# A change to a kernel

A Trainium2 kernel in raw Bass. Each change is traced through the code before it is run; then its result is given, and at the end why.

## The inputs

From the reference program:

~~~python
kernel_name = 'mk_perceiver_d2_seqx_r4_64f019'
~~~

The reference program's inputs, by name, type and shape:

~~~text
x: float32 [16, 64, 256]
ctx_1024: float32 [16, 256, 256]
mask_BxS2_ik0: int32 [16, 256]
L0_xattn_ln_l_w: float32 [256]
L0_xattn_ln_l_b: float32 [256]
L0_xattn_ln_c_w: float32 [256]
L0_xattn_ln_c_b: float32 [256]
L0_xattn_Wq: float32 [256, 1024]
L0_xattn_Wkv: float32 [256, 2048]
L0_xattn_Wo: float32 [1024, 256]
L0_xattn_bo: float32 [256]
L0_attn_wq: float32 [256, 64]
L0_attn_bq: float32 [64]
L0_attn_wqc: float32 [64, 128]
L0_attn_bqc: float32 [128]
L0_attn_wqr: float32 [256, 128]
L0_attn_bqr: float32 [128]
L0_attn_wkv: float32 [256, 64]
L0_attn_bkv: float32 [64]
L0_attn_wkr: float32 [256, 128]
L0_attn_bkr: float32 [128]
L0_attn_wkc: float32 [64, 128]
L0_attn_bkc: float32 [128]
L0_attn_wv: float32 [64, 256]
L0_attn_bv: float32 [256]
L0_attn_wo: float32 [256, 256]
L0_attn_bo: float32 [256]
L0_ffn_ln1_g: float32 [256]
L0_ffn_ln1_b: float32 [256]
L0_ffn_ln2_g: float32 [256]
L0_ffn_ln2_b: float32 [256]
L0_ffn_Wq: float32 [256, 256]
L0_ffn_Wk: float32 [256, 256]
L0_ffn_Wv: float32 [256, 256]
L0_ffn_Wo: float32 [256, 256]
L0_ffn_Wg: float32 [256, 8]
L0_ffn_W1: float32 [8, 256, 1024]
L0_ffn_b1: float32 [8, 1024]
L0_ffn_W2: float32 [8, 1024, 256]
L0_ffn_b2: float32 [8, 256]
L1_xattn_Wq: float32 [256, 256]
L1_xattn_bq: float32 [256]
L1_xattn_Wk: float32 [256, 256]
L1_xattn_bk: float32 [256]
L1_xattn_Wv: float32 [256, 256]
L1_xattn_bv: float32 [256]
L1_xattn_Wo: float32 [256, 256]
L1_xattn_bo: float32 [256]
L1_attn_W_Q: float32 [256, 256]
L1_attn_W_K: float32 [256, 256]
L1_attn_W_V: float32 [256, 256]
L1_attn_W_O: float32 [256, 256]
L1_ffn_k0: bool [512, 1024]
L1_ffn_k1: bool [1024, 1024]
L1_ffn_k2: bool [1024, 256]
L1_ffn_s0: float32 []
L1_ffn_s1: float32 []
L1_ffn_s2: float32 []
~~~

## The kernel

This version passes the check below. Parts that the changes do not touch are left out, as marked.

~~~python
from contextlib import ExitStack
import numpy as np
import concourse.bass as bass
from concourse import mybir
F32 = mybir.dt.float32
F32R = mybir.dt.float32r
BF16 = mybir.dt.bfloat16
U8 = mybir.dt.uint8
U32 = mybir.dt.uint32
I32 = mybir.dt.int32
ALU = mybir.AluOpType
ACT = mybir.ActivationFunctionType
AX_X = mybir.AxisListType.X
P = 128
B, N, D, S = 16, 64, 256, 256
T = B * N // P
KD = D // P
H = 16
INNER = 1024
E, F = 8, 1024
FT = F // P
# ... lines 22 to 25 left out
COLS = {}
# ... lines 27 to 31 left out
def build(nc, a, out, upto=9):
    with ExitStack() as ctx:
        at = [(nc.sbuf_base + 31) // 32 * 32]
        def sb(name, shape, dt=F32):
            size = int(np.prod(shape[1:])) * (1 if dt == U8 else 2 if dt == BF16 else 4)
            here = at[0]
            at[0] += (size + 31) // 32 * 32
            assert at[0] <= nc.sbuf_usable_end, (name, at[0])
            return nc.alloc_sbuf_tensor_at(name, shape, dt, offset=here)
        def sem(name):
            return ctx.enter_context(nc.semaphore(name))
        ps = ctx.enter_context(nc.psum_tensor("ps", [P, 8, 512], F32))
# ... lines 44 to 61 left out
        ln_ve = sb("ln_ve", [P, 5])
# ... lines 63 to 68 stand in the diff
        mark = at[0]
# ... lines 70 to 73 left out
            g["lat"] = sb(tag + "lat", [P, D])
# ... lines 75 to 84 left out
            g["rinv"] = sb(tag + "rinv", [P, 2, 4])
            g["nmax"] = sb(tag + "nmax", [P, 2, 4])
            return g
        X0 = cross_buffers("x0", 8, INNER)
# ... lines 89 to 94 left out
        hT = sb("hT", [P, KD, P])
        qT = sb("qT", [P, KD, P])
        kTs = sb("kTs", [P, KD, P])
        cqkvT = sb("cqkvT", [P, P])
# ... lines 99 to 103 left out
        vbd = [sb(f"vbd{i}", [P, 2, 8, 2, 16]) for i in range(2)]
# ... lines 105 to 109 left out
        ffw0 = sb("ffw0", [P, KD, F], F32R)
        ffw1 = sb("ffw1", [P, FT, F], F32R)
        ffw2 = sb("ffw2", [P, FT, D], F32R)
        ffraw = sb("ffraw", [P, 2, 2, F], U8)
# ... lines 114 to 133 left out
        X1 = cross_buffers("x1", KD, D, h1_at)
# ... lines 135 to 142 left out
        ld = {k: sem("ld_" + k) for k in ("x", "const", "x0w", "mla", "sq0", "sq1", "xw", "pad", "wg", "b2")}
# ... lines 144 to 146 left out
        setup = sem("setup")
# ... lines 148 to 154 stand in the diff
            with e.Fori(0, T // 2 - 1) as i:
                for s in range(2):
# ... lines 157 to 162 stand in the diff
                last = nc.vector.bn_stats(ln_st[:, i, :], src)
            last.then_inc(ln_stats, 1)
            dve.wait_ge(ln_stats, idx + 1)
            dve.sem_inc(dve_go, 1)
            for i in range(len(srcs)):
                last = nc.vector.bn_aggr(ln_mv[:, i, :], ln_st[:, i, :])
            last.then_inc(ln_aggr, 1)
        def ln_rstd_pool(pool, k, idx):
            pool.wait_ge(ln_aggr, idx + 1)
            nc.gpsimd.tensor_tensor(ln_ve[:, 0:k], ln_mv[:, 0:k, 1], eps[:, 0:k], ALU.add).then_inc(ln_eps, 1)
            pool.wait_ge(ln_eps, idx + 1)
            nc.gpsimd.tensor_tensor(ln_rs[:, 0:k], ln_ve[:, 0:k], neghalf[:, 0:k], ALU.pow).then_inc(ln_rstd, 1)
        def ln_apply(dve, srcs, dsts, idx):
            dve.wait_ge(ln_rstd, idx + 1)
# ... lines 177 to 182 stand in the diff
                fill_done0 = sem(f"x{l}_fill_done0")
# ... lines 184 to 201 left out
                y_done = sem(f"x{l}_y_done")
# ... lines 203 to 209 stand in the diff
            c.first = {k: c.fills.index(k) for k in ("cT", "lat", "k", "v", "q")}
            c.kg = 8 if l == 0 else KD
            c.fill_done, c.fill_free = (c.fill_done0, c.fill_done1), (c.fill_free0, c.fill_free1)
# ... lines 213 to 220 stand in the diff
                kind, i, bank, m = c.fills[j], j - c.first[c.fills[j]], j % 2, c.per * t + j // 2
# ... lines 222 to 231 stand in the diff
                    for tok in range(4):
                        last = nc.tensor.transpose(dst[:, tok * P:tok * P + P], src[:, tok, i * P:i * P + P], ident)
                elif kind == "lat":
                    last = nc.tensor.transpose(dst[:, 0:P], g["lat"][:, i * P:i * P + P], ident)
# ... lines 236 to 278 left out
            def pad2(t, b):
                one = padneg[:, bass.ds(2 * t + b, 1), :]
# ... lines 281 to 290 left out
            def values(t, s, un):
# ... lines 292 to 297 left out
                for j in range(4):
                    p = 4 * hf + j
                    for kt in range(2):
                        if l == 0:
                            dst, w = ps[:, XV, j * P:j * P + P], g["v"][s][:, 2 * b + kt, p * P:p * P + P]
                        else:
                            dst, w = ps[32 * j:32 * j + 32, XV, 0:P], g["v"][s][:, 2 * b + kt, p * 32:p * 32 + 32]
                        last = nc.tensor.matmul(dst, w, g["pT"][un % 2][:, 2 * j + kt, :], start=(kt == 0), stop=(kt == 1))
                last.then_inc(c.pv_done, 1)
            def project(t):
                pe.wait_ge(c.y_free, t + 1)
                pe.wait_ge(c.pv_free, 4 * t + 5)
                for k in range(c.kg):
                    last = nc.tensor.matmul(ps[:, XY, 0:D], g["attT"][:, k, :], g["wo"][:, k, :], start=(k == 0), stop=(k == c.kg - 1))
                last.then_inc(c.y_done, 1)
# ... lines 313 to 318 left out
            def step(t, s, nxt):
# ... lines 320 to 331 left out
        def evacuate(eng, c, t, s, j):
            g, l = c.g, c.l
            kind, i, bank, m = c.fills[j], j - c.first[c.fills[j]], j % 2, c.per * t + j // 2
            src = ps[:, XF[bank], :]
# ... lines 336 to 365 left out
        def act_cross(act, c):
            g, l = c.g, c.l
            def exps(t, un):
                n, slot = 4 * t + un, un % 2
                act.wait_ge(c.clip_done, n + 1)
                for j in range(4):
# ... lines 372 to 374 left out
                    else:
                        if j == 0:
                            act.wait_ge(c.p_free, n + 1)
                        last = nc.scalar.activation(g["p"][slot][:, j, :], ps[:, XS + j // 2, (j % 2) * S:(j % 2) * S + S], ACT.Exp,
                                                    bias=g["nmax"][:, slot, j:j + 1], scale=0.25, accum_out=g["sum"][:, slot, j:j + 1])
# ... lines 380 to 391 left out
            def step(t, s, nxt):
# ... lines 393 to 403 left out
                    move_pT(t, un)
# ... lines 405 to 411 stand in the diff
                    srcs = [g["cin"][:, s, k, :] for k in range(4)] + [xt]
# ... lines 413 to 429 stand in the diff
                        for bank in range(2):
                            dve.wait_ge(c.fill_free[bank], c.per * t + c.first["k"] // 2 + 1)
# ... lines 432 to 458 left out
            def pick(t, un):
# ... lines 460 to 467 left out
                else:
                    nc.vector.tensor_scalar(g["pv0"][:, :], ps[:, XV, 0:N], par_of[:, 0:1], vec("xbv", hf), ALU.mult, ALU.add).then_inc(c.pv0_done, 1)
# ... lines 470 to 481 stand in the diff
                for s in range(2):
# ... lines 483 to 496 left out
            def step(t, s, nxt, more):
                for un in range(4):
# ... lines 499 to 514 left out
                    if more and un < 3:
                        if un == 1:
# ... lines 517 to 536 stand in the diff
                nc.gpsimd.tensor_tensor(g["p"][slot][:, :, :], g["p"][slot][:, :, :],
                                        g["rinv"][:, slot, :].rearrange("p (j o) -> p j o", o=1).broadcast_to((P, 4, S)),
                                        ALU.mult).then_inc(c.norm_done, 1)
# ... lines 540 to 544 left out
            with pool.Fori(0, T // 2 - 1) as i:
                for s in range(2):
                    t = 2 * i + s
                    scale_p(t, 1)
                    norm(t + 2, 0)
                    scale_p(t, 2)
# ... lines 551 to 560 stand in the diff
            lat_ps = sem("sa_lat_ps")
            lat = sem("sa_lat")
# ... lines 563 to 565 left out
            rope = sem("sa_rope")
# ... lines 567 to 573 stand in the diff
            max = sem("sa_max")
# ... lines 575 to 577 left out
            rinv = sem("sa_rinv")
            norm = sem("sa_norm")
# ... lines 580 to 584 left out
            y_free = sem("sa_y_free")
# ... lines 586 to 602 stand in the diff
                    last.then_inc(SA.lat_ps, 1)
# ... lines 604 to 608 left out
                    pe.wait_ge(SA.lat, g + 1)
# ... lines 610 to 634 stand in the diff
                pe.wait_ge(SA.kbd, g + 1)
# ... lines 636 to 643 left out
            def probs_T(t):
                g = g0 + t
                pe.wait_ge(SA.norm, g + 1)
                for j in range(8):
                    last = nc.tensor.transpose(ps[:, 5 + j // 4, (j % 4) * P:(j % 4) * P + P],
                                               pr[:, 2 * j:2 * j + 2, :].rearrange("p h n -> p (h n)"), ident)
                last.then_inc(SA.pT_ps, 1)
            def values(t, s):
                g = g0 + t
                pe.wait_ge(SA.pT, g + 1)
                pe.wait_ge(SA.vbd, g + 2)
                pe.wait_ge(SA.y_free, g + 1)
                for j in range(8):
                    for b in range(2):
                        last = nc.tensor.matmul(ps[32 * (j % 4):32 * (j % 4) + 32, 7, (j // 4) * P + 64 * b:(j // 4) * P + 64 * b + 64],
                                                vbd[s][:, b, j, :, :].rearrange("p a d -> p (a d)"), prT[:, j, 64 * b:64 * b + 64],
                                                start=True, stop=True, skip_group_check=True)
                last.then_inc(SA.att_ps, 1)
# ... lines 662 to 667 left out
                last.then_inc(SA.y_ps, 1)
# ... lines 669 to 687 stand in the diff
                act.wait_ge(SA.hT_ps, g0 + t + 1)
                if L == 1:
                    for k in range(KD):
                        last = nc.scalar.activation(hT[:, k, :], ps[:, 0, k * P:k * P + P], ACT.Identity, bias=vec("ln1_b", k), scale=vec("ln1_g", k))
# ... lines 692 to 710 stand in the diff
                nc.scalar.activation(pr[:, :, :], pr[:, :, :], ACT.Exp, scale=0.25).then_inc(SA.exp, 1)
            def probs_T(t):
                act.wait_ge(SA.pT_ps, g0 + t + 1)
# ... lines 714 to 746 stand in the diff
                cos, sin = cst[:, C_COS:C_COS + P], cst[:, C_SIN:C_SIN + P]
                for i, (bias, tab) in enumerate((("bqr", cos), ("bqs", sin), ("bkr", cos), ("bks", sin))):
                    last = nc.vector.scalar_tensor_tensor(rope[:, i, :], ps[:, 2, i * P:i * P + P], vec(bias), tab, ALU.add, ALU.mult)
                last.then_inc(SA.roped0, 1)
                dve.wait_ge(SA.roped0, g + 1)
# ... lines 752 to 759 stand in the diff
                last.then_inc(SA.vbd, 1)
            def spread_k(t):
# ... lines 762 to 768 stand in the diff
                        last = nc.vector.tensor_tensor(kbd[:, hf, b, :, :], src.rearrange("p (o n) -> p o n", o=1).broadcast_to((P, 8, N)),
                                                       head_of.rearrange("p (h o) -> p h o", o=1).broadcast_to((P, 8, N)), ALU.mult)
                last.then_inc(SA.kbd, 1)
            def softmax_a(t):
                g = g0 + t
                sc = ps[:, 3:5, :].rearrange("p a (h n) -> p (a h) n", n=N)
                dve.wait_ge(SA.s_ps, g + 1)
                nc.vector.tensor_reduce(smax[:, :], sc, AX_X, ALU.max).then_inc(SA.max, 1)
                dve.wait_ge(SA.max, g + 1)
                nc.vector.tensor_tensor(pr[:, :, :], sc, smax[:, :].rearrange("p (h o) -> p h o", o=1).broadcast_to((P, H, N)),
                                        ALU.subtract).then_inc(SA.sub, 1)
            def softmax_b(t):
                g = g0 + t
                dve.wait_ge(SA.exp, g + 1)
                nc.vector.tensor_reduce(ssum[:, :], pr[:, :, :], AX_X, ALU.add).then_inc(SA.sum, 1)
                dve.wait_ge(SA.sum, g + 1)
                nc.vector.reciprocal(srinv[:, :], ssum[:, :]).then_inc(SA.rinv, 1)
            def attention(t):
                dve.wait_ge(SA.att_ps, g0 + t + 1)
                if L == 0:
                    for k in range(KD):
                        last = nc.vector.tensor_scalar(sattT[:, k, :], ps[:, 7, k * P:k * P + P], vec("bv0", k), None, ALU.add)
# ... lines 791 to 797 stand in the diff
                dve.wait_ge(SA.y_ps, g + 1)
                first = ut if L == 1 else xt
                nc.vector.tensor_tensor(first, ps[:, 7, 256:512], first, ALU.add).then_inc(SA.y_free, 1)
                dve.wait_ge(SA.y_free, g + 2)
                if L == 0:
                    nc.vector.tensor_tensor(xt, xt, rows[:, 1, :], ALU.add).then_inc(SA.x_done, 1)
                elif L == 1:
# ... lines 805 to 867 stand in the diff
            router_ps = sem("mo_router_ps")
# ... lines 869 to 881 left out
            w1_free = sem("mo_w1_free")
# ... lines 883 to 891 stand in the diff
                last.then_inc(MO.mT_ps, 1)
            tiles(pe, lambda t, s, nxt: rows_T(t, s))
# ... lines 894 to 929 left out
            def step(e, s, nxt):
                hidden(e, s, 1)
                outputs(e, s, 0)
                if nxt:
                    hidden(e + 1, 1 - s, 0)
                outputs(e, s, 1)
            tiles(pe, step)
        def act_moe(act):
            act.sem_inc(MO.mT, 2)
            act.sem_inc(MO.w1_free, 4)
            def rows_T(t, s, nxt):
                act.wait_ge(MO.mT_ps, t + 1)
                act.sem_inc(act_go, 1)
                for k in range(KD):
                    last = nc.scalar.activation(mT[:, k, bass.ds(t * P, P)], ps[:, s, k * P:k * P + P], ACT.Identity,
                                                bias=vec("ln2_b", k), scale=vec("ln2_g", k))
                last.then_inc(MO.mT, 1)
# ... lines 947 to 954 left out
            def hidden(e, s, c):
                for f in range(FT):
                    act.wait_ge(MO.w1_ps, 16 * e + 8 * c + f + 1)
                    act.sem_inc(act_go, 1)
                    nc.scalar.activation(h1[c][:, f, :], ps[:, f % 4, :], ACT.Gelu_apprx_tanh,
                                         bias=col[:, bass.ds(e * FT + (COLS["b1"][0] + f), 1)]).then_inc(MO.w1_free, 1)
            def step(e, s, nxt):
                for c in range(2):
# ... lines 963 to 973 stand in the diff
                if nxt:
# ... lines 975 to 1016 left out
            dve.sem_inc(MO.w2_free, 4)
            def step(e, s, nxt):
                for c in range(2):
                    for i in range(4):
                        n = 8 * e + 4 * c + i
                        dve.wait_ge(MO.w2_ps, n + 1)
# ... lines 1023 to 1033 stand in the diff
            xT_hi = sem("ff_xT_hi")
# ... lines 1035 to 1042 left out
        PIECES = [("w0", 0), ("w0", 1), ("w1", 0), ("w1", 1), ("w1", 2), ("w1", 3), ("w2", 0)]
        def pool_ff_weights(pool):
            for n, (w, i) in enumerate(PIECES):
# ... lines 1046 to 1049 left out
                if w == "w1":
                    last = nc.gpsimd.tensor_scalar(ffw1[:, 2 * i:2 * i + 2, :], raw[:, :, :], 2.0, -1.0, ALU.mult, ALU.add)
# ... lines 1052 to 1071 stand in the diff
                    last.then_inc(FF.xT_ps, 1)
# ... lines 1073 to 1092 left out
        def act_ff(act):
            act.sem_inc(FF.r_free, 4)
            act.wait_ge(FF.scale, 2)
            with act.Fori(0, 2) as c:
# ... lines 1097 to 1099 left out
                for layer in range(2):
                    for f in range(FT):
                        n = 16 * c + 8 * layer + f
                        act.wait_ge(FF.r_ps, n + 1)
# ... lines 1104 to 1110 stand in the diff
                dve.sem_inc(k, v)
            dve.wait_ge(SA.y_free, 3 * T + 1)
# ... lines 1113 to 1122 stand in the diff
                for layer, dst in enumerate((f0, f1)):
                    for f in range(FT):
                        n = 16 * c + 8 * layer + f
                        dve.wait_ge(FF.r_free, n + 5)
                        nc.vector.tensor_copy(dst[0][:, f, :], fh[f % 2][:, :]).then_inc(FF.hi, 1)
                        dve.wait_ge(FF.hi, n + 1)
                        nc.vector.tensor_tensor(dst[1][:, f, :], fh[f % 2][:, :], dst[0][:, f, :].bitcast(F32), ALU.subtract).then_inc(FF.split, 1)
                        dve.wait_ge(FF.split, n + 1)
                        dve.sem_inc(FF.h_free, 1)
                for i in range(4):
# ... lines 1133 to 1140 stand in the diff
                sp.dma_start(dst, src).then_inc(s, 16)
            def weight(name):
                return a[name].rearrange("(k p) n -> p k n", p=P)
            def ctx_tile(l, t, s):
                sp.dma_start((X0, X1)[l]["cin"][:, s, :, :], y_at[bass.ds(t, 1), :, :, :].rearrange("o p k d -> p (o k) d")).then_inc(ld_ctx[l][s], 16)
            def expert(e, s):
                sp.dma_start(ew1[s][:, :, :], a["L0_ffn_W1"][bass.ds(e, 1), :, :].rearrange("o (k p) n -> p (o k) n", p=P)).then_inc(ld_e[s], 16)
                sp.dma_start(ew2[s][:, :, :], a["L0_ffn_W2"][bass.ds(e, 1), :, :].rearrange("o (k p) n -> p (o k) n", p=P)).then_inc(ld_e[s], 16)
# ... lines 1149 to 1161 left out
            sp.wait_ge(pool_setup, 4)
# ... lines 1163 to 1168 left out
            for i, w in enumerate("QKVO"):
# ... lines 1170 to 1176 stand in the diff
            sp.wait_ge(pool_setup, 6)
            whole(b2[0:E, :], a["L0_ffn_b2"], ld["b2"])
            for i, w in enumerate(("Wq", "Wk", "Wv", "Wo")):
                whole(xw[:, :, i, :], weight("L1_xattn_" + w), ld["xw"])
# ... lines 1181 to 1187 stand in the diff
                elif w == "w1":
                    whole(ffraw[:, n % 2, :, :], weight("L1_ffn_k1")[:, 2 * i:2 * i + 2, :], ld_ff[n % 2])
                else:
                    whole(ffraw[:, n % 2, :, :].rearrange("p a n -> p (a n)").rearrange("p (k d) -> p k d", d=D), weight("L1_ffn_k2"), ld_ff[n % 2])
            if upto >= 2:
                with sp.Fori(0, E // 2 - 1) as i:
                    for s in range(2):
                        sp.wait_ge(MO.w2_ps, 8 * (2 * i + s) + 8)
# ... lines 1196 to 1206 left out
            if upto >= 5:
                for c in range(2):
                    sp.wait_ge(FF.y_free, 4 * c + 6)
                    sp.dma_start(out_v[:, 4 * c:4 * c + 4, :], x[:, 4 * c:4 * c + 4, :]).then_inc(stored, 16)
            else:
                s_, v_ = [(X[0].x_done, T), (SA.x_done, T), (MO.w2_free, 8 * E + 4), (X[1].x_done, T), (SA.y_free, 3 * T + 1)][upto]
                sp.wait_ge(s_, v_)
                sp.dma_start(out_v[:, 0:4, :], x[:, 0:4, :]).then_inc(stored, 16)
                sp.dma_start(out_v[:, 4:8, :], x[:, 4:8, :]).then_inc(stored, 16)
            if upto < 5:
                for k, v in (("b2", 16), ("xw", 64), ("wg", 16), ("sq0", 64), ("sq1", 64), ("mla", 160)):
                    sp.wait_ge(ld[k], v)
# ... lines 1219 to 1226 stand in the diff
            nc.gpsimd.memset(eps[:, :], EPS).then_inc(pool_setup, 1)
# ... lines 1228 to 1232 left out
            pool.wait_ge(X[0].x_done, T)
            nc.gpsimd.memset(b2[:, :], 0.0).then_inc(pool_setup, 1)
            pool.wait_ge(ld["pad"], 16)
            nc.gpsimd.tensor_scalar(padneg[0:1, :, :], maskrow[0:1, :, :], 0.0, NEG, ALU.is_equal, ALU.mult).then_inc(pool_setup, 1)
            nc.gpsimd.memset(gate[:, :, :], 0.0).then_inc(pool_setup, 1)
            if upto >= 1:
                pool_self(pool, 0)
            if upto >= 2:
                pool_self(pool, 1)
                pool_moe(pool)
            pool_ff_weights(pool)
            if upto >= 3:
# ... lines 1245 to 1252 stand in the diff
            act_cross(act, X[0])
# ... lines 1254 to 1344 left out
~~~

## The check

Each version is built for the chip and then run in the instruction-level simulator with its race detector on. The run must end, and the outputs must be finite and agree with the reference within bounds. A version can fail by a data race, a semaphore race, a deadlock, NaN or inf, wrong values, a read of memory that it has not written, or a refusal by the build. The simulator fills memory that was never written with NaN and refuses most reads of bytes that still belong to an earlier tile.

## Change 1, to the kernel above

~~~diff
--- before.py
+++ after.py
@@ -63,6 +63,12 @@
         ln_rs = sb("ln_rs", [P, 5])
         neghalf = sb("neghalf", [P, 5])
         eps = sb("eps", [P, 5])
+        rn_st = sb("rn_st", [P, 6])
+        rn_cur = sb("rn_cur", [P, 2, 2])
+        rn_tmp = sb("rn_tmp", [P, 2, 4])
+        rn_mean = sb("rn_mean", [P, T])
+        rn_rs = sb("rn_rs", [P, T])
+        rn_rs2 = sb("rn_rs2", [P, T])
         def vec(name, i=0):
             at0, _ = COLS[name]
             return col[:, at0 + i:at0 + i + 1]
@@ -148,7 +154,8 @@
         pool_setup = sem("pool_setup")
         ln_stats, ln_aggr, ln_eps, ln_rstd = (sem(k) for k in ("ln_stats", "ln_aggr", "ln_eps", "ln_rstd"))
         ln_done = sem("ln_done")
-        dve_go, act_go = sem("dve_go"), sem("act_go")
+        dve_go, act_go, pool_go = sem("dve_go"), sem("act_go"), sem("pool_go")
+        rn_stats, rn_aggr, rn_eps, rn_twice, rn_rstd, rn_done = (sem(k) for k in ("rn_stats", "rn_aggr", "rn_eps", "rn_twice", "rn_rstd", "rn_done"))
         stored = sem("stored")
         block = ctx.enter_context(nc.Block())
         def tiles(e, step):
@@ -157,6 +164,12 @@
                     step(2 * i + s, s, True)
             step(T - 2, 0, True)
             step(T - 1, 1, False)
+        def tiles2(e, step):
+            with e.Fori(0, T // 2 - 1) as i:
+                for s in range(2):
+                    step(2 * i + s, s, True, True)
+            step(T - 2, 0, True, False)
+            step(T - 1, 1, False, False)
         def ln_statistics(dve, srcs, idx):
             dve.sem_inc(dve_go, 1)
             for i, src in enumerate(srcs):
@@ -177,6 +190,39 @@
             for i, (src, dst) in enumerate(zip(srcs, dsts)):
                 last = nc.vector.tensor_scalar(dst, src, ln_mv[:, i, 0:1], ln_rs[:, i:i + 1], ALU.subtract, ALU.mult)
             last.then_inc(ln_done, 1)
+        ROW_BASE = {k: i * T for i, k in enumerate(("mla", "ffn", "moe", "x1", "attn", "mlp"))}
+        def row_statistics(dve, src, s, idx):
+            dve.wait_ge(rn_rstd, idx + 1)
+            dve.sem_inc(dve_go, 1)
+            nc.vector.bn_stats(rn_st[:, :], src).then_inc(rn_stats, 1)
+            dve.wait_ge(rn_stats, idx + 1)
+            dve.sem_inc(dve_go, 1)
+            nc.vector.bn_aggr(rn_cur[:, s, :], rn_st[:, :]).then_inc(rn_aggr, 1)
+        def row_rstd(pool, t, s, phase):
+            idx = ROW_BASE[phase] + t
+            var, one, tmp = rn_cur[:, s, 1:2], bass.ds(t, 1), rn_tmp[:, s, :]
+            pool.wait_ge(rn_aggr, idx + 1)
+            nc.gpsimd.tensor_tensor(tmp[:, 0:1], var, eps[:, 0:1], ALU.add).then_inc(rn_eps, 1)
+            nc.gpsimd.tensor_copy(rn_mean[:, one], rn_cur[:, s, 0:1])
+            pool.wait_ge(rn_eps, idx + 1)
+            if phase != "ffn":
+                pool.sem_inc(pool_go, 1)
+                nc.gpsimd.tensor_tensor(rn_rs[:, one], tmp[:, 0:1], neghalf[:, 0:1], ALU.pow).then_inc(rn_rstd, 1)
+                return
+            rs, v2, rs2 = tmp[:, 1:2], tmp[:, 2:3], tmp[:, 3:4]
+            for i, (dst, p, q, op) in enumerate(((rs, tmp[:, 0:1], neghalf[:, 0:1], ALU.pow), (v2, var, rs, ALU.mult), (v2, v2, rs, ALU.mult),
+                                                 (v2, v2, eps[:, 0:1], ALU.add), (rs2, v2, neghalf[:, 0:1], ALU.pow))):
+                nc.gpsimd.tensor_tensor(dst, p, q, op).then_inc(rn_twice, 1)
+                pool.wait_ge(rn_twice, 5 * t + i + 1)
+            pool.sem_inc(pool_go, 1)
+            nc.gpsimd.tensor_copy(rn_rs[:, one], rs)
+            nc.gpsimd.tensor_tensor(rn_rs2[:, one], rs2, rs, ALU.mult).then_inc(rn_rstd, 1)
+        def row_apply(dve, t, src, dsts, phase):
+            idx, one = ROW_BASE[phase] + t, bass.ds(t, 1)
+            dve.wait_ge(rn_rstd, idx + 3)
+            for dst, rs in zip(dsts, (rn_rs, rn_rs2)):
+                last = nc.vector.tensor_scalar(dst, src, rn_mean[:, one], rs[:, one], ALU.subtract, ALU.mult)
+            last.then_inc(rn_done, 1)
         XS, XF, XT, XV, XY = 0, (2, 3), (4, 5), 6, 7
         def cross(l):
             class c:
@@ -203,7 +249,7 @@
                 y_free = sem(f"x{l}_y_free")
                 x_done = sem(f"x{l}_x_done")
                 q_spread = sem(f"x{l}_q_spread")
-            c.l, c.g = l, (X0, X1)[l]
+            c.l, c.g, c.next = l, (X0, X1)[l], ("mla", "attn")[l]
             c.fills = ["cT"] * 2 + ["lat"] * 2 + ["q"] * 2 + (["k"] * 8 + ["v"] * 8 if l == 0 else ["k"] * 2 + ["v"] * 2)
             c.groups = ((0, 8), (8, 12), (12, 16), (16, 22)) if l == 0 else ((0, 6), (6, 7), (7, 8), (8, 10))
             c.per = len(c.fills) // 2
@@ -213,8 +259,6 @@
             c.pT_done, c.pT_free = (c.pT_done0, c.pT_done1), (c.pT_free0, c.pT_free1)
             return c
         X = [cross(0), cross(1)]
-        LN_BASE = {"x0": 0, "mla": 2 * T, "ffn": 3 * T, "moe": 5 * T, "x1": 6 * T, "attn": 7 * T, "mlp": 8 * T}
-        LN_COUNT = 9 * T
         def pe_cross(pe, c):
             g, l = c.g, c.l
             def fill(t, s, j):
@@ -222,10 +266,10 @@
                 dst = ps[:, XF[bank], :]
                 if j == 0:
                     if l == 0:
-                        pe.wait_ge(ln_done, LN_BASE["x0"] + 2 * t + 2)
+                        pe.wait_ge(ln_done, 2 * t + 2)
                     else:
                         pe.wait_ge(ld_ctx[1][s], 8 * (t - s) + 16)
-                        pe.wait_ge(ln_done, LN_BASE["x1"] + t + 1)
+                        pe.wait_ge(rn_done, ROW_BASE["x1"] + t + 1)
                 pe.wait_ge(c.fill_free[bank], m + 1)
                 if kind == "cT":
                     src = g["cn"] if l == 0 else g["cin"][:, s]
@@ -405,7 +449,6 @@
             tiles(act, step)
         def dve_cross(dve, c):
             g, l = c.g, c.l
-            base = LN_BASE["x0" if l == 0 else "x1"]
             def norm(t, s, part):
                 xt = x[:, bass.ds(t, 1), :].rearrange("p a d -> p (a d)")
                 if l == 0:
@@ -413,17 +456,15 @@
                     dsts = [g["cn"][:, k, :] for k in range(4)] + [g["lat"][:, :]]
                     if part == 0:
                         dve.wait_ge(ld_ctx[0][s], 8 * (t - s) + 16)
-                        ln_statistics(dve, srcs, base + 2 * t)
+                        ln_statistics(dve, srcs, 2 * t)
                     elif part == 1:
-                        ln_apply(dve, srcs, dsts, base + 2 * t)
-                        dve.wait_ge(ln_done, base + 2 * t + 1)
-                        ln_statistics(dve, [g["lat"][:, :]], base + 2 * t + 1)
+                        ln_apply(dve, srcs, dsts, 2 * t)
+                        dve.wait_ge(ln_done, 2 * t + 1)
+                        ln_statistics(dve, [g["lat"][:, :]], 2 * t + 1)
                     else:
-                        ln_apply(dve, [g["lat"][:, :]], [g["lat"][:, :]], base + 2 * t + 1)
-                elif part == 0:
-                    ln_statistics(dve, [xt], base + t)
+                        ln_apply(dve, [g["lat"][:, :]], [g["lat"][:, :]], 2 * t + 1)
                 elif part == 1:
-                    ln_apply(dve, [xt], [g["lat"][:, :]], base + t)
+                    row_apply(dve, t, xt, [g["lat"][:, :]], "x1")
             def spread_q(t, s):
                 for i in range(KD):
                     if i == 0:
@@ -470,12 +511,16 @@
                     dve.wait_ge(c.pv0_done, n + 1)
                     last = nc.vector.scalar_tensor_tensor(g["attT"][:, hf, cols], ps[:, XV, N:2 * N], par_of[:, 1:2], g["pv0"][:, :], ALU.mult, ALU.add)
                 last.then_inc(c.pv_free, 1)
-            def residual(t):
+            def residual(t, s):
                 xt = x[:, bass.ds(t, 1), :].rearrange("p a d -> p (a d)")
                 dve.wait_ge(c.y_done, t + 1)
                 nc.vector.tensor_tensor(xt, ps[:, XY, 0:D], xt, ALU.add).then_inc(c.y_free, 1)
                 dve.wait_ge(c.y_free, t + 2)
                 nc.vector.tensor_tensor(xt, xt, rows[:, 0 if l == 0 else 2, :], ALU.add).then_inc(c.x_done, 1)
+                dve.wait_ge(c.x_done, t + 1)
+                row_statistics(dve, xt, s, ROW_BASE[c.next] + t)
+            if l == 0:
+                dve.sem_inc(rn_rstd, 2)
             for k, v in ((c.fill_free[1], 1), (c.s_free, 1), (c.pT_free[1], 1), (c.pv_free, 1), (c.y_free, 1), (c.p_free, 2)):
                 dve.sem_inc(k, v)
             if l == 0:
@@ -517,20 +562,13 @@
                             dve.wait_ge(c.fill_done[0], c.per * (t + 1) + 2)
                             dve.wait_ge(c.fill_done[1], c.per * (t + 1) + 2)
                         norm(t + 2, s, un)
-                residual(t)
-            with dve.Fori(0, T // 2 - 1) as i:
-                for s in range(2):
-                    step(2 * i + s, s, True, True)
-            step(T - 2, 0, True, False)
-            step(T - 1, 1, False, False)
+                residual(t, s)
+            tiles2(dve, step)
         def pool_cross(pool, c):
             g, l = c.g, c.l
-            base = LN_BASE["x0" if l == 0 else "x1"]
             def norm(t, part):
                 if l == 0:
-                    ln_rstd_pool(pool, (5, 1)[part], base + 2 * t + part)
-                elif part == 0:
-                    ln_rstd_pool(pool, 1, base + t)
+                    ln_rstd_pool(pool, (5, 1)[part], 2 * t + part)
             def scale_p(t, un):
                 n, slot = 4 * t + un, un % 2
                 pool.wait_ge(c.rinv_done, n + 1)
@@ -551,10 +589,14 @@
                     norm(t + 2, 1)
                     scale_p(t, 3)
                     scale_p(t + 1, 0)
+                    row_rstd(pool, t, s, c.next)
             for un in range(1, 8):
                 scale_p(T - 2 + un // 4, un % 4)
+                if un == 4:
+                    row_rstd(pool, T - 2, 0, c.next)
+            row_rstd(pool, T - 1, 1, c.next)
         y_at = ctx_views(a["ctx_1024"])
-        LAYERS = ("mla", "ffn", "attn")
+        LAYERS, NEXT = ("mla", "ffn", "attn"), ("ffn", "moe", "mlp")
         class SA:
             hT_ps = sem("sa_hT_ps")
             hT = sem("sa_hT")
@@ -567,7 +609,8 @@
             qk_ps = sem("sa_qk_ps")
             q_ps = sem("sa_q_ps")
             q = sem("sa_q")
-            kv_ps = sem("sa_kv_ps")
+            k_ps = sem("sa_k_ps")
+            v_ps = sem("sa_v_ps")
             kbd = sem("sa_kbd")
             vbd = sem("sa_vbd")
             s_ps = sem("sa_s_ps")
@@ -586,17 +629,17 @@
             x_done = sem("sa_x_done")
         def pe_self(pe, L):
             sq = w_sq[0 if L == 1 else 1]
-            per = 2 if L == 1 else 1
-            base, g0 = LN_BASE[LAYERS[L]], T * L
+            g0, v_bank = T * L, 1 if L == 0 else 2
             def rows_T(t):
-                pe.wait_ge(ln_done, base + per * t + per)
+                pe.wait_ge(rn_done, ROW_BASE[LAYERS[L]] + t + 1)
+                if not isinstance(t, int) or t > 0:
+                    pe.wait_ge(SA.q, g0 + t)
                 for k in range(KD):
                     last = nc.tensor.transpose(ps[:, 0, k * P:k * P + P], h[:, k * P:k * P + P], ident)
                 last.then_inc(SA.hT_ps, 1)
-            def project(t, s):
+            def project_qk(t):
                 g = g0 + t
                 pe.wait_ge(SA.hT, g + 1)
-                pe.wait_ge(SA.vbd, g + 1)
                 if L == 0:
                     for k in range(KD):
                         last = nc.tensor.matmul(ps[:, 0, 256:384], w_mla[:, k, 0:P], hT[:, k, :], start=(k == 0), stop=(k == 1))
@@ -610,25 +653,25 @@
                     nc.tensor.matmul(ps[:, 0, 384:512], w_mlac[:, 0:P], cqkvT[:, :], start=True, stop=True)
                     nc.tensor.matmul(ps[:, 0, 0:P], w_mlac[:, P:2 * P], cqkvT[:, :], start=True, stop=True).then_inc(SA.q_ps, 1)
                 else:
-                    for i in range(KD):
-                        for k in range(KD):
-                            last = nc.tensor.matmul(ps[:, 0, 256 + i * P:384 + i * P], sq[:, k, 0, i * P:i * P + P], hT[:, k, :],
-                                                    start=(k == 0), stop=(k == 1))
-                    last.then_inc(SA.q_ps, 1)
-                    for i in range(KD):
-                        for k in range(KD):
-                            nc.tensor.matmul(ps[:, 1, i * P:i * P + P], sq[:, k, 1, i * P:i * P + P], hT[:, k, :],
-                                             start=(k == 0), stop=(k == 1))
+                    for bank, at0, w, done in ((1, 0, 1, SA.k_ps), (0, 256, 0, SA.q_ps)):
+                        for i in range(KD):
+                            for k in range(KD):
+                                last = nc.tensor.matmul(ps[:, bank, at0 + i * P:at0 + i * P + P], sq[:, k, w, i * P:i * P + P], hT[:, k, :],
+                                                        start=(k == 0), stop=(k == 1))
+                        last.then_inc(done, 1)
+            def project_v(t):
+                g = g0 + t
+                pe.wait_ge(SA.vbd, g + 1)
                 ks = 1 if L == 0 else KD
                 for b in range(2):
                     for k in range(ks):
                         for par in range(2):
                             w = w_mlac[:, 2 * P:2 * P + D] if L == 0 else sq[:, k, 2, :]
                             v_in = cqkvT[:, 64 * b:64 * b + 64] if L == 0 else hT[:, k, 64 * b:64 * b + 64]
-                            last = nc.tensor.matmul(ps[64 * par:64 * par + 64, 1, 256 + P * b:256 + P * b + P], v_in,
+                            last = nc.tensor.matmul(ps[64 * par:64 * par + 64, v_bank, 256 + P * b:256 + P * b + P], v_in,
                                                     w.rearrange("p (j a d) -> p a j d", a=2, d=16)[:, par, :, :],
                                                     start=(k == 0), stop=(k == ks - 1), skip_group_check=True)
-                last.then_inc(SA.kv_ps, 1)
+                last.then_inc(SA.v_ps, 1)
             def scores(t):
                 g = g0 + t
                 pe.wait_ge(SA.q, g + 1)
@@ -669,19 +712,25 @@
             pe.wait_ge(ld["mla"] if L == 0 else ld["sq0"] if L == 1 else ld["sq1"], 160 if L == 0 else 64)
             pe.wait_ge(setup, 5)
             rows_T(0)
-            project(0, 0)
+            project_qk(0)
+            project_v(0)
+            rows_T(1)
             scores(0)
-            def step(t, s, nxt):
-                if nxt:
-                    rows_T(t + 1)
+            project_qk(1)
+            project_v(1)
+            def step(t, s, nxt, more):
                 probs_T(t)
-                if nxt:
-                    project(t + 1, 1 - s)
-                values(t, s)
+                if more:
+                    rows_T(t + 2)
                 if nxt:
                     scores(t + 1)
+                if more:
+                    project_qk(t + 2)
+                values(t, s)
+                if more:
+                    project_v(t + 2)
                 output(t)
-            tiles(pe, step)
+            tiles2(pe, step)
         def act_self(act, L):
             g0 = T * L
             def rows_T(t):
@@ -692,19 +741,19 @@
                 else:
                     last = nc.scalar.activation(hT[:, :, :], ps[:, 0, 0:256], ACT.Copy)
                 last.then_inc(SA.hT, 1)
+            def latent(t):
+                act.wait_ge(SA.lat_ps, g0 + t + 1)
+                nc.scalar.activation(cqkvT[:, :], ps[:, 0, 256:384], ACT.Gelu, bias=vec("bqkv")).then_inc(SA.lat, 1)
             def project(t):
                 g = g0 + t
+                act.wait_ge(SA.q_ps, g + 1)
                 if L == 0:
-                    act.wait_ge(SA.lat_ps, g + 1)
-                    nc.scalar.activation(cqkvT[:, :], ps[:, 0, 256:384], ACT.Gelu, bias=vec("bqkv")).then_inc(SA.lat, 1)
-                    act.wait_ge(SA.q_ps, g + 1)
                     nc.scalar.activation(qT[:, 0, :], ps[:, 0, 384:512], ACT.Gelu, bias=vec("bqc"))
                     nc.scalar.activation(kTs[:, 0, :], ps[:, 0, 0:P], ACT.Gelu, bias=vec("bkc"))
                     act.wait_ge(SA.rope, g + 1)
                     nc.scalar.activation(qT[:, 1, :], rope[:, 0, :], ACT.Gelu)
                     nc.scalar.activation(kTs[:, 1, :], rope[:, 2, :], ACT.Gelu).then_inc(SA.q, 1)
                 else:
-                    act.wait_ge(SA.q_ps, g + 1)
                     nc.scalar.activation(qT[:, :, :], ps[:, 0, 256:512], ACT.Copy).then_inc(SA.q, 1)
             def exps(t):
                 act.wait_ge(SA.sub, g0 + t + 1)
@@ -714,33 +763,34 @@
                 for i in range(2):
                     last = nc.scalar.activation(prT[:, 4 * i:4 * i + 4, :], ps[:, 5 + i, :], ACT.Copy)
                 last.then_inc(SA.pT, 1)
-            rows_T(0)
-            project(0)
-            exps(0)
-            def step(t, s, nxt):
+            for t in range(2):
+                rows_T(t)
+                if L == 0:
+                    latent(t)
+                project(t)
+                if t == 0:
+                    exps(t)
+            def step(t, s, nxt, more):
+                probs_T(t)
+                if more:
+                    rows_T(t + 2)
+                    if L == 0:
+                        latent(t + 2)
+                    else:
+                        project(t + 2)
                 if nxt:
-                    rows_T(t + 1)
-                probs_T(t)
-                if nxt:
-                    project(t + 1)
                     exps(t + 1)
-            tiles(act, step)
+                if more and L == 0:
+                    project(t + 2)
+            tiles2(act, step)
         def dve_self(dve, L, x_sem, x_val):
-            per = 2 if L == 1 else 1
-            base, g0 = LN_BASE[LAYERS[L]], T * L
-            def norm_a(t):
-                xt = x[:, bass.ds(t, 1), :].rearrange("p a d -> p (a d)")
-                ln_statistics(dve, [xt], base + per * t)
-            def norm_b(t):
+            g0 = T * L
+            def norm(t):
                 xt = x[:, bass.ds(t, 1), :].rearrange("p a d -> p (a d)")
                 ut = u[:, bass.ds(t, 1), :].rearrange("p a d -> p (a d)")
                 if not isinstance(t, int) or g0 + t > 0:
                     dve.wait_ge(SA.hT_ps, g0 + t)
-                ln_apply(dve, [xt], [ut if L == 1 else h[:, :]], base + per * t)
-                if L == 1:
-                    dve.wait_ge(ln_done, base + per * t + 1)
-                    ln_statistics(dve, [ut], base + per * t + 1)
-                    ln_apply(dve, [ut], [h[:, :]], base + per * t + 1)
+                row_apply(dve, t, xt, [ut, h[:, :]] if L == 1 else [h[:, :]], LAYERS[L])
             def rotate(t):
                 g = g0 + t
                 dve.wait_ge(SA.rope_ps, g + 1)
@@ -752,8 +802,8 @@
                 nc.vector.tensor_tensor(rope[:, 0, :], rope[:, 0, :], rope[:, 1, :], ALU.add)
                 nc.vector.tensor_tensor(rope[:, 2, :], rope[:, 2, :], rope[:, 3, :], ALU.add).then_inc(SA.rope, 1)
             def spread_v(t, s):
-                dve.wait_ge(SA.kv_ps, g0 + t + 1)
-                v = ps[:, 1, 256:512].rearrange("p (b j d) -> p b j d", b=2, j=8)
+                dve.wait_ge(SA.v_ps, g0 + t + 1)
+                v = ps[:, 1 if L == 0 else 2, 256:512].rearrange("p (b j d) -> p b j d", b=2, j=8)
                 for par in range(2):
                     r = slice(64 * par, 64 * par + 64)
                     last = nc.vector.tensor_copy(vbd[s][r, :, :, par, :], v[r, :, :, :])
@@ -762,7 +812,7 @@
                 if L == 0:
                     dve.wait_ge(SA.q, g0 + t + 1)
                 else:
-                    dve.wait_ge(SA.kv_ps, g0 + t + 1)
+                    dve.wait_ge(SA.k_ps, g0 - T + t + 1)
                 for hf in range(KD):
                     for b in range(2):
                         src = kTs[:, hf, 64 * b:64 * b + 64] if L == 0 else ps[:, 1, hf * P + 64 * b:hf * P + 64 * b + 64]
@@ -791,7 +841,7 @@
                 else:
                     last = nc.vector.tensor_copy(sattT[:, :, :], ps[:, 7, 0:256])
                 last.then_inc(SA.att, 1)
-            def residual(t):
+            def residual(t, s):
                 g = g0 + t
                 xt = x[:, bass.ds(t, 1), :].rearrange("p a d -> p (a d)")
                 ut = u[:, bass.ds(t, 1), :].rearrange("p a d -> p (a d)")
@@ -805,63 +855,55 @@
                     nc.vector.tensor_tensor(xt, xt, ut, ALU.add).then_inc(SA.x_done, 1)
                 else:
                     dve.sem_inc(SA.x_done, 1)
+                if L == 0:
+                    dve.wait_ge(SA.x_done, g + 1)
+                row_statistics(dve, ut if L == 1 else xt, s, ROW_BASE[NEXT[L]] + t)
             dve.wait_ge(x_sem, x_val)
             if L == 0:
                 dve.sem_inc(SA.vbd, 1)
                 dve.sem_inc(SA.y_free, 1)
                 for s in range(2):
                     nc.vector.memset(vbd[s][:, :, :, :, :], 0.0).then_inc(setup, 1)
-            def prepare(t, s):
+            for t in range(2):
+                norm(t)
+                if t == 1:
+                    softmax_a(0)
                 if L == 0:
                     rotate(t)
-                    spread_v(t, s)
-                    spread_k(t)
-                else:
-                    spread_k(t)
-                    spread_v(t, s)
-            norm_a(0)
-            norm_b(0)
-            prepare(0, 0)
-            softmax_a(0)
-            norm_a(1)
-            norm_b(1)
-            softmax_b(0)
+                spread_k(t)
+                if t == 1:
+                    softmax_b(0)
+                spread_v(t, t)
             def step(t, s, nxt, more):
                 if more:
-                    norm_a(t + 2)
-                if nxt:
-                    prepare(t + 1, 1 - s)
-                attention(t)
+                    norm(t + 2)
                 if nxt:
                     softmax_a(t + 1)
                 if more:
-                    norm_b(t + 2)
-                residual(t)
+                    if L == 0:
+                        rotate(t + 2)
+                    else:
+                        spread_k(t + 2)
                 if nxt:
                     softmax_b(t + 1)
-            with dve.Fori(0, T // 2 - 1) as i:
-                for s in range(2):
-                    step(2 * i + s, s, True, True)
-            step(T - 2, 0, True, False)
-            step(T - 1, 1, False, False)
+                attention(t)
+                if more:
+                    spread_v(t + 2, s)
+                    if L == 0:
+                        spread_k(t + 2)
+                residual(t, s)
+            tiles2(dve, step)
         def pool_self(pool, L):
-            per = 2 if L == 1 else 1
-            base, g0 = LN_BASE[LAYERS[L]], T * L
-            def norm(t):
-                for i in range(per):
-                    ln_rstd_pool(pool, 1, base + per * t + i)
             def scale_p(t):
-                pool.wait_ge(SA.rinv, g0 + t + 1)
+                pool.wait_ge(SA.rinv, T * L + t + 1)
                 nc.gpsimd.tensor_tensor(pr[:, :, :], pr[:, :, :], srinv[:, :].rearrange("p (h o) -> p h o", o=1).broadcast_to((P, H, N)),
                                         ALU.mult).then_inc(SA.norm, 1)
-            norm(0)
-            norm(1)
+            def step(t, s, nxt):
+                if nxt:
+                    scale_p(t + 1)
+                row_rstd(pool, t, s, NEXT[L])
             scale_p(0)
-            with pool.Fori(0, T // 2 - 1) as i:
-                for s in range(2):
-                    norm(2 * i + s + 2)
-                    scale_p(2 * i + s + 1)
-            scale_p(T - 1)
+            tiles(pool, step)
         class MO:
             mT_ps = sem("mo_mT_ps")
             mT = sem("mo_mT")
@@ -883,9 +925,8 @@
             w2_ps = sem("mo_w2_ps")
             w2_free = sem("mo_w2_free")
         def pe_moe(pe):
-            base = LN_BASE["moe"]
             def rows_T(t, s):
-                pe.wait_ge(ln_done, base + t + 1)
+                pe.wait_ge(rn_done, ROW_BASE["moe"] + t + 1)
                 pe.wait_ge(MO.mT, t + 1)
                 for k in range(KD):
                     last = nc.tensor.transpose(ps[:, s, k * P:k * P + P], h[:, k * P:k * P + P], ident)
@@ -963,11 +1004,8 @@
                     hidden(e, s, c)
             tiles(act, step)
         def dve_moe(dve):
-            base = LN_BASE["moe"]
             def norm(t):
-                ut = u[:, bass.ds(t, 1), :].rearrange("p a d -> p (a d)")
-                ln_statistics(dve, [ut], base + t)
-                ln_apply(dve, [ut], [h[:, :]], base + t)
+                row_apply(dve, t, u[:, bass.ds(t, 1), :].rearrange("p a d -> p (a d)"), [h[:, :]], "moe")
             dve.wait_ge(SA.x_done, 2 * T)
             norm(0)
             def step_norm(t, s, nxt):
@@ -1023,11 +1061,14 @@
                         dve.wait_ge(MO.w2_free, n + 1)
                         nc.vector.scalar_tensor_tensor(x[:, 4 * c + i, :], ps[:, 4 + i, 0:D], gate[:, 4 * c + i, bass.ds(e, 1)], x[:, 4 * c + i, :],
                                                        ALU.mult, ALU.add).then_inc(MO.w2_free, 1)
+                        if not nxt:
+                            dve.wait_ge(MO.w2_free, n + 5)
+                            row_statistics(dve, x[:, 4 * c + i, :], i % 2, ROW_BASE["x1"] + 4 * c + i)
             tiles(dve, step)
         def pool_moe(pool):
-            tiles(pool, lambda t, s, nxt: ln_rstd_pool(pool, 1, LN_BASE["moe"] + t))
+            tiles(pool, lambda t, s, nxt: row_rstd(pool, t, s, "x1"))
         class FF:
-            raw_free = sem("ff_raw_free")
+            w0 = sem("ff_w0")
             w = sem("ff_w")
             scale = sem("ff_scale")
             xT_ps = sem("ff_xT_ps")
@@ -1052,20 +1093,16 @@
                 else:
                     last = nc.gpsimd.tensor_scalar(ffw2[:, :, :], raw.rearrange("p a n -> p (a n)").rearrange("p (k d) -> p k d", d=D), 2.0, -1.0, ALU.mult, ALU.add)
                 last.then_inc(FF.w, 1)
-                pool.wait_ge(FF.w, n + 1)
-                pool.sem_inc(FF.raw_free, 1)
         def dve_ff_weights(dve):
-            dve.sem_inc(FF.raw_free, 2)
             for n in range(KD):
                 dve.wait_ge(ld_ff[n], 32)
-                nc.vector.tensor_tensor(ffw0[:, n, :], ffraw[:, n, 0, :], ffraw[:, n, 1, :], ALU.subtract).then_inc(FF.w, 1)
-                dve.wait_ge(FF.w, n + 1)
-                dve.sem_inc(FF.raw_free, 1)
+                nc.vector.tensor_tensor(ffw0[:, n, :], ffraw[:, n, 0, :], ffraw[:, n, 1, :], ALU.subtract).then_inc(FF.w0, 1)
         def pe_ff(pe):
-            pe.wait_ge(FF.w, len(PIECES))
+            pe.wait_ge(FF.w0, KD)
+            pe.wait_ge(FF.w, len(PIECES) - KD)
             with pe.Fori(0, 2) as c:
                 for i in range(4):
-                    pe.wait_ge(ln_done, LN_BASE["mlp"] + 4 * c + i + 1)
+                    pe.wait_ge(rn_done, ROW_BASE["mlp"] + 4 * c + i + 1)
                     pe.wait_ge(FF.xT, 4 * c + i + 1)
                     for k in range(KD):
                         last = nc.tensor.transpose(ps[:, i % 2, k * P:k * P + P], h[:, k * P:k * P + P], ident)
@@ -1104,7 +1141,6 @@
                         act.wait_ge(FF.h_free, n + 1)
                         nc.scalar.activation(fh[f % 2][:, :], ps[:, 2 + f % 4, :], ACT.Relu, scale=ffs[:, layer:layer + 1]).then_inc(FF.r_free, 1)
         def dve_ff(dve):
-            base = LN_BASE["mlp"]
             nc.vector.tensor_scalar(ffs[:, 0:1], vec("s0"), 4.0, None, ALU.mult).then_inc(FF.scale, 1)
             nc.vector.tensor_scalar(ffs[:, 1:2], vec("s1"), 2.0, None, ALU.mult).then_inc(FF.scale, 1)
             for k, v in ((FF.xT, 2), (FF.h_free, 2), (FF.y_free, 2)):
@@ -1113,10 +1149,9 @@
             with dve.Fori(0, 2) as c:
                 for i in range(4):
                     xt = x[:, bass.ds(4 * c + i, 1), :].rearrange("p a d -> p (a d)")
-                    ln_statistics(dve, [xt], base + 4 * c + i)
                     if i > 0:
                         dve.wait_ge(FF.xT_ps, 4 * c + i)
-                    ln_apply(dve, [xt], [h[:, :]], base + 4 * c + i)
+                    row_apply(dve, 4 * c + i, xt, [h[:, :]], "mlp")
                     dve.wait_ge(FF.xT_hi, 4 * c + i + 1)
                     nc.vector.tensor_tensor(fxT[1][:, :, i * P:i * P + P], ps[:, i % 2, 0:D].rearrange("p (k n) -> p k n", k=2),
                                             fxT[0][:, :, i * P:i * P + P].bitcast(F32), ALU.subtract).then_inc(FF.xT, 1)
@@ -1133,8 +1168,6 @@
                     xt = x[:, bass.ds(4 * c + i, 1), :].rearrange("p a d -> p (a d)")
                     dve.wait_ge(FF.y_ps, 4 * c + i + 1)
                     nc.vector.scalar_tensor_tensor(xt, ps[:, 6 + i % 2, 0:D], vec("s2"), xt, ALU.mult, ALU.add).then_inc(FF.y_free, 1)
-        def pool_ff(pool):
-            tiles(pool, lambda t, s, nxt: ln_rstd_pool(pool, 1, LN_BASE["mlp"] + t))
         @block.sync
         def _(sp):
             def whole(dst, src, s):
@@ -1170,7 +1203,7 @@
                 whole(w_sq[1][:, :, i, :], weight("L1_attn_W_" + w), ld["sq1"])
             with sp.Fori(0, T // 2 - 1) as i:
                 for s in range(2):
-                    sp.wait_ge(ln_done, LN_BASE["x0"] + 2 * (2 * i + s) + 2)
+                    sp.wait_ge(ln_done, 2 * (2 * i + s) + 2)
                     ctx_tile(0, 2 * i + s + 2, s)
             sp.wait_ge(X[0].x_done, T)
             whole(maskrow[0:1, :, :], a["mask_BxS2_ik0"].rearrange("(o b) s -> o b s", o=1), ld["pad"])
@@ -1181,7 +1214,8 @@
             for e in range(2):
                 expert(e, e)
             for n, (w, i) in enumerate(PIECES):
-                sp.wait_ge(FF.raw_free, n + 1)
+                if n >= 2:
+                    sp.wait_ge(FF.w0 if n < 4 else FF.w, n - 1 if n < 4 else n - 3)
                 if w == "w0":
                     for half in range(2):
                         whole(ffraw[:, n % 2, half, :], a["L1_ffn_k0"][half * D + i * P:half * D + i * P + P, :], ld_ff[n % 2])
@@ -1219,8 +1253,10 @@
                 for i in range(2):
                     sp.wait_ge(ld_e[i], 32)
             sp.wait_ge(stored, 32)
-            sp.wait_ge(dve_go, 2 * LN_COUNT)
-            sp.wait_ge(act_go, T + 2 * E * FT)
+            if upto >= 5:
+                sp.wait_ge(dve_go, 2 * (2 * T + len(ROW_BASE) * T))
+                sp.wait_ge(pool_go, len(ROW_BASE) * T)
+                sp.wait_ge(act_go, T + 2 * E * FT)
         @block.gpsimd
         def _(pool):
             nc.gpsimd.memset(neghalf[:, :], -0.5).then_inc(pool_setup, 1)
@@ -1245,8 +1281,6 @@
                 pool_cross(pool, X[1])
             if upto >= 4:
                 pool_self(pool, 2)
-            if upto >= 5:
-                pool_ff(pool)
         @block.scalar
         def _(act):
             act.wait_ge(ld["const"], 48)
~~~

### Trace

1. Hunks in order.
- SBUF: `rn_st`, `rn_cur`, `rn_tmp`, `rn_mean`, `rn_rs`, `rn_rs2`, under 200 bytes per partition together.
- Semaphores: `pool_go` and six `rn_*`; helper `tiles2`.
- `row_statistics` (DVE), `row_rstd` (Pool), `row_apply` (DVE), `ROW_BASE` of six phases.
- Cross: `c.next`, waits moved from `ln_done` to `rn_done`, statistics in `residual`, `row_rstd` in `pool_cross`.
- Self: `kv_ps` split into `k_ps` and `v_ps`; v goes to bank 2 for L≥1; PE, ACT, DVE and Pool reordered two tiles ahead.
- MoE: `row_apply` in `norm`; `row_statistics` for "x1" in the last expert; `pool_moe` now runs `row_rstd(..., "x1")`.
- FF: `raw_free` removed, `w0` added, `pe_ff` waits changed, `pool_ff` removed.
- SP: waits for the raw pieces changed; final counts changed.

2. Statistics protocol. `dve.sem_inc(rn_rstd, 2)` comes first. `row_statistics` at idx waits `rn_rstd >= idx + 1`, so the Pool has finished idx-2, the last user of slot `s` in `rn_cur`. idx 0 passes on 2; idx 2 needs 3, given by the Pool's idx 0; idx 47 needs 48, given by idx 45. `row_apply` waits `idx + 3`, which is 2 plus idx+1 finished rows. Phase order is mla 0-7, ffn 8-15, moe 16-23, x1 24-31, attn 32-39, mlp 40-47, matching the DVE's order of production.

3. Can a later phase overwrite `rn_mean[:, t]` too soon? The Pool writes it only after `rn_aggr >= idx + 1`, and that `bn_aggr` follows the previous phase's `row_apply` of the same t on the DVE, a strict FIFO queue, with other waits between. The ffn double normalisation gives `rs2 = rs * (var*rs*rs + eps)^-0.5`, the variance of the normalised row, whose mean is 0. Its Pool chain waits on `rn_twice` at 5t+1 to 5t+5, so each in-place step sees its input.

4. Counts. `dve_go`: 2 for each of 2T old and 6T new statistics, 128 in all, equal to `2 * (2 * T + 6 * T)`. `pool_go`: one per row, 48. Both agree.

5. Self, PSUM. Bank 0: `rows_T(t+2)` waits `SA.q >= g0+t+2`, so ACT has read q of t+1. Bank 1 for L≥1: k of t+2 is written after `scores(t+1)`, which waited `SA.kbd`, so the DVE has read k of t+1. Bank 2 for L≥1: `project_v(t+2)` waits `SA.vbd >= g+1`, which is the spread of t+1. TensorE matmuls complete in program order according to the Trainium skill's TensorE page, so `k_ps` for t+2 also covers the reads of `kbd` by `scores(t+1)`. `vbd[s]` is rewritten after `v_ps(t+2)`, which follows `values(t)`. `hT` and `cqkvT` are rewritten only after `project_v(t+1)`. No conflict in these.

6. Self, liveness. L0 prologue: PE `rows_T(1)` needs `norm(1)` and `SA.q >= 1`; the DVE reaches `norm(1)` after spreading tile 0, which PE and ACT have fed. Then `scores(0)`, `softmax_a(0)`, `exps(0)`, ACT `rows_T(1)`. Middle trip: `exps(t+1)` precedes L0's `project(t+2)`, and `rotate(t+2)` precedes `softmax_b(t+1)`; each side finds its input. The Pool takes `scale_p(t+1)`, then `row_rstd(t)`, matching `softmax_b(t+1)` before `residual(t)`. The last two steps drop the t+2 parts on every engine. It moves.

7. Cross. The Pool's `row_rstd(t, ...)` follows `scale_p(t+1, 0)`. The DVE's `residual(t, s)` ends step t, before the next step. The inner DVE and PE lines are left out; the printed placement shows no cycle.

8. MoE last expert. With n = 56 + 4c + i, `w2_free` starts at 4, and after this instruction reaches n+5, the value waited for. Rows come in order 0 to 7 with slot `i % 2`. The "x1" statistics therefore exist only at e = 7.

9. Raw pieces on SP: n=2 waits `FF.w0 >= 1`; n=3 waits `FF.w0 >= 2`; n=4 waits `FF.w >= 1`; n=5 waits 2; n=6 waits 3. The slot arithmetic is right, and `pe_ff` waits 2 and 5, which also fit. Who raises `FF.w`? Only `pool_ff_weights`.

10. Where does the Pool reach that function? Its program reads `pool_self(pool, 1)`, `pool_moe(pool)`, `pool_ff_weights(pool)`, and the diff leaves that order. `pool_moe` was the moe normalisation, finished before the experts ran. Now it is `row_rstd(pool, t, s, "x1")`, whose first trip does `pool.wait_ge(rn_aggr, idx + 1)` with idx = 24, so 25. mla, ffn and moe give exactly 24 increments. The 25th is the `if not nxt` block of the DVE at e = 7, c = 0, i = 0.

11. Can the DVE reach e = 7? It waits `MO.w2_ps >= 57`, for which PE needs the later experts. SP loads experts 0 and 1 with `for e in range(2): expert(e, e)`, and then runs the whole `PIECES` loop. The remaining loads belong to `with sp.Fori(0, E // 2 - 1)` with its `sp.wait_ge(MO.w2_ps, ...)`, after the pieces; the body's `expert` call is left out, but `ew1[s]` has two slots, so expert 2 cannot be loaded before expert 0 is used.

12. Close the circle. SP at n=4 waits `FF.w >= 1`, raised by the Pool after `pool_moe`. The Pool waits for `rn_aggr` 25, from the DVE at expert 7. Expert 7 needs weights that SP loads after n=6. Could `FF.w` get 1 from elsewhere? The DVE now raises `FF.w0` only. In the old code `pool_moe` waited only for moe normalisation, so this chain was open. Each wait here is certain, whatever the timing.

13. Weighing. The statistics, banks and self-attention reordering hold in the printed lines, and nothing earlier shows a race. The circle SP, Pool, DVE/PE is met on every schedule once two experts have been processed. The forecast is a deadlock in the MoE phase: SP in the `PIECES` loop, the Pool in `row_rstd` for "x1", and PE waiting for the weights of expert 2.

Verdict before the run: it deadlocks (chance of passing: 3 in 100).

### Result

The version deadlocked.

~~~text
DeadlockException: Deadlock detected!
simulate(): machine quiescent with 6 timeline(s) still parked — deadlock:
  Core 0: PL waits for DVE, DVE waits for PE, PE waits for SP, SP waits for PL.
  The program has branches, so an instruction said to be still to come may never run.
  Core 0: PL is stuck at I-708 (TensorTensor, kernel.py:205): rn_aggr (Sem129) is 24 and must be >= 25. DVE I-3532 (BNStatsAggregate, kernel.py:200) would add 1, but comes 38 instructions after I-3456, where DVE is stuck; 15 more instructions would add to it.
  Core 0: DVE is stuck at I-3456 (EventSemaphore, just before kernel.py:1062): mo_w2_ps (Sem227) is 12 and must be >= 13. PE I-6086 (Matmult, kernel.py:966) adds 1 on each pass of its loop, and PE is stuck in that loop at I-6309; 31 more instructions would add to it.
  Core 0: PE is stuck at I-6309 (RegisterAlu, just before kernel.py:958): ld_e0 (Sem114) is 32 and must be >= 64. SP I-275 (DMACopy, kernel.py:1180) would add 16, but comes 7 instructions after I-252, where SP is stuck; 1 more instruction would add to it.
  Core 0: SP is stuck at I-252 (DMACopy, kernel.py:1174): ff_w (Sem230) is 0 and must be >= 1. PL I-750 (TensorScalarPtr, kernel.py:1092) would add 1, but comes 23 instructions after I-708, where PL is stuck; 4 more instructions would add to it.
  Core 0: ACT is stuck at I-1426 (EventSemaphore, just before kernel.py:1000): mo_w1_ps (Sem225) is 32 and must be >= 33. PE I-6037 (Matmult, kernel.py:958) adds 1 on each pass of its loop, and PE is stuck in that loop at I-6309; 55 more instructions would add to it.
~~~

## Trying a fix

Steps 10 to 12 found this circle: PL at rn_aggr 24 of 25, DVE at mo_w2_ps 12 of 13, PE at ld_e0 32 of 64, SP at ff_w 0 of 1. Running pool_ff_weights before pool_moe breaks the Pool's edge and keeps the new statistics.

~~~diff
--- before.py
+++ after.py
@@ -1276,6 +1276,7 @@
             if upto >= 2:
                 pool_self(pool, 1)
+            pool_ff_weights(pool)
+            if upto >= 2:
                 pool_moe(pool)
-            pool_ff_weights(pool)
             if upto >= 3:
                 pool_cross(pool, X[1])
~~~

SP has already passed pieces 2 and 3, so the Pool can convert them, raise FF.w to 5 and release SP for expert 2. The Pool then reaches pool_moe before DVE index 26 needs its first x1 row. No count or space changes. The remaining risk is a fault in the second cross layer, the last self layer or the final feed-forward, which the deadlock hid; their printed counts agree. Chance of passing: 86 in 100.

The patched version passed the check.

The run confirms that the order of the two Pool calls was the fault, and that the later cross, self-attention and feed-forward phases, hidden by the deadlock, pass in the simulator; the patched version was not run on a chip. The text before the run shortens two points. Converting pieces 2 and 3 raises `FF.w` only to 2, which lets SP load pieces 4 and 5; the conversion of piece 4 makes it 3, which lets SP load piece 6 and go on to the experts. No wait brings the Pool to `pool_moe` before DVE index 26; if the Pool is later, the DVE waits on `rn_rstd` until the Pool's first "x1" row is done, and that row needs nothing from index 26. The waits inside `pool_ff_weights` and some lines that place buffers are left out, so that the conversion may run this early rests on the pass. The patch cures the fault. No part of the change is given up: only the Pool's "x1" rows now queue behind the conversion of five pieces.

## Why change 1 failed

The deciding rule comes from the code and the message: each engine meets the waits of its own stream in order, and for each semaphore of the circle the increments still to come lie behind a wait of that circle. Before the change, `pool_moe` waited only for the moe normalisation, which needs no expert, so its place in front of `pool_ff_weights` was harmless. A chip would hang too, since the debugging page of the Trainium skill names unsatisfiable semaphore waits as a cause of hangs; not run.

The trace in hindsight. The forecast was right, and steps 10 to 12 decided it.

Step 1 is false of the Pool in "reordered two tiles ahead": a step of `pool_self` takes `scale_p(t + 1)` and then `row_rstd` of t, as step 6 says.

Step 13 is false in "once two experts have been processed". PE calls `hidden(e + 1, 1 - s, 0)` before `outputs(e, s, 1)`, so it stops with `mo_w2_ps` at 12 of the 16 that two experts give.

Steps 7 and 11 leaned on left-out lines, the inner cross steps and the body of the SP expert loop. The message settles the second: a DMACopy still to come on SP would add to `ld_e0`. That the failing run reached the experts shows that cross 0 and self layers 0 and 1 did not deadlock; the patched version's pass settles the remaining phases in the simulator.

To carry over. When an in-order engine is given work that waits for a later phase, list what that engine does after it, and check whether the later phase needs any of it, through the other engines' queues as well.
